# A change to a kernel

A Trainium2 kernel in Tile for eight cores. Each change is traced through the code before it is run; then its result is given, and at the end why.

## The inputs

From the reference program:

~~~python
kernel_name = 'mk_audio_tower_d1_tok_audfeat768_r4_2f3e78'
~~~

The reference program's inputs, by name, type and shape, before any split over the cores:

~~~text
x: bfloat16 [4, 750, 192]
L0_tok_gamma: bfloat16 [192]
L0_tok_beta: bfloat16 [192]
L0_tok_w: bfloat16 [192]
L0_tok_b: bfloat16 [1]
L0_attn_Wq: bfloat16 [192, 192]
L0_attn_Wk: bfloat16 [192, 192]
L0_attn_Wv: bfloat16 [192, 192]
L0_attn_Wproj: bfloat16 [192, 192]
L0_ffn_Wg: bfloat16 [192, 8]
L0_ffn_W1: bfloat16 [8, 192, 768]
L0_ffn_b1: bfloat16 [8, 768]
L0_ffn_W2: bfloat16 [8, 768, 192]
L0_ffn_b2: bfloat16 [8, 192]
~~~

## The kernel

This version passes the check below.

~~~python
import contextlib
import numpy as np
import ml_dtypes
import concourse.bass as bass
import concourse.tile as tile
from concourse import mybir
F32 = mybir.dt.float32
BF = mybir.dt.bfloat16
F16 = mybir.dt.float16
U32 = mybir.dt.uint32
OP = mybir.AluOpType
ACTF = mybir.ActivationFunctionType
NB, N, D, KEEP = 4, 750, 192, 525
PT, NCH = 125, 6
NH, HD = 12, 16
C = 528
Q = 264
E, DF, NM = 8, 768, 6
DG = D + 16
class Half:
    def __init__(self, name, j0, n, T, chunks):
        self.name, self.j0, self.n, self.T, self.TP, self.chunks = name, j0, n, T, n // T, chunks
HA = Half("A", 0, 128, 1, (0, 1))
HB = Half("B", 128, 136, 2, (2, 3, 4))
def input_shard_spec():
    return {"x": (("core_a", "core_b"), None, None)}
def _consts():
    bf = ml_dtypes.bfloat16
    fold = np.zeros((128, 128), np.float32)
    for k in range(128):
        for m in range(128):
            if k // 32 == m // 32 and k % 16 == m % 16:
                fold[k, m] = 1
    i2 = np.concatenate([np.eye(64), np.eye(64)], 0).astype(np.float32)
    perm = np.zeros((192, 384), np.float32)
    for h in range(NH):
        base = (h // 4) * 128 + (h % 4) * 32
        for d in range(HD):
            perm[h * 16 + d, base + d] = 1
            if d % 2 == 0:
                perm[h * 16 + d + 1, base + 16 + d] = -1
            else:
                perm[h * 16 + d - 1, base + 16 + d] = 1
    permk = np.zeros((128, 768), np.float32)
    permk[:96, :384] = perm[:96]
    permk[:96, 384:] = perm[96:]
    io8 = np.tile(np.arange(8, dtype=np.float32)[None], (128, 1))
    cb = np.concatenate([permk, fold, i2, io8], 1).astype(bf)
    tab = np.zeros((8, 128, 832), np.float16)
    cs = np.zeros((8, 128, C), np.float32)
    freq = 1.0 / 10000.0 ** (np.arange(8, dtype=np.float32) / 8)
    for pid in range(8):
        h = pid % 2
        pos = np.arange(C) ^ h
        tab[pid, :, :C] = pos
        cols = [np.arange(64), np.tile(np.arange(72), 3), np.tile(np.arange(8), 3)]
        tab[pid, :, C:] = pos[:128, None] <= (2 * np.concatenate(cols) + h)[None, :]
        ang = pos[None, :].astype(np.float32) * freq[:, None].astype(np.float32)
        for s in range(4):
            for d in range(16):
                cs[pid, 32 * s + d] = np.cos(ang[d // 2])
                cs[pid, 32 * s + 16 + d] = np.sin(ang[d // 2])
    return cb, tab, cs
def weave(*plan):
    for gen, k in plan:
        i = 0
        while k is None or i < k:
            if next(gen, "end") == "end":
                break
            i += 1
def run(gen):
    for _ in gen:
        pass
def kernel(tc, ins, outs):
    nc = tc.nc
    out = outs[0]
    cb_np, tab_np, cs_np = _consts()
    d_cb = nc.inline_tensor(cb_np, name="cst_bf")
    d_tab = nc.inline_tensor(tab_np, name="cst_tab")
    d_cs = nc.inline_tensor(cs_np, name="cst_cs")
    MM = nc.tensor.matmul
    st = contextlib.ExitStack()
    with st:
        con = st.enter_context(tc.sbuf_pool(name="con", bufs=1))
        wk = st.enter_context(tc.sbuf_pool(name="wk", bufs=1))
        ps = st.enter_context(tc.psum_pool(name="ps", bufs=1))
        def sbank(p, name):
            return ps.tile([p, 512], F32, name=name, tag="s", bufs=4)
        def bank(p, name, tag):
            return ps.tile([p, 512], F32, name=name, tag=tag, bufs=1)
        everyA = con.tile([HA.TP, 8, D], BF, name="everyA")
        everyB = con.tile([HB.TP, 2, 8, D], BF, name="everyB")
        xg = con.tile([PT, NCH, DG], BF, name="xg")
        x = xg[:, :, 0:D]
        xsrc = ins["x"][0].rearrange("(c p) d -> p c d", p=PT)
        nc.sync.dma_start(out=x[:, 0:3, :], in_=xsrc[:, 0:3, :])
        nc.scalar.dma_start(out=x[:, 3:6, :], in_=xsrc[:, 3:6, :])
        gcol = con.tile([96, 2, 2], BF, name="gcol")
        nc.sync.dma_start(out=gcol[:, 0, :], in_=ins["L0_tok_gamma"][:].rearrange("(k p) -> p k", p=96))
        nc.sync.dma_start(out=gcol[:, 1, :], in_=ins["L0_tok_w"][:].rearrange("(k p) -> p k", p=96))
        wgn = con.tile([96, 2, 8], BF, name="wgn")
        nc.sync.dma_start(out=wgn[:], in_=ins["L0_ffn_Wg"][:, :].rearrange("(k p) e -> p k e", p=96))
        pid = nc.sync.partition_id()
        cb = con.tile([128, cb_np.shape[1]], BF, name="cb")
        wqkv = {}
        for nm in ("Wk", "Wq", "Wv", "Wproj"):
            wqkv[nm] = con.tile([96, 2, D], BF, name=nm)
        def wload(nm):
            nc.sync.dma_start(out=wqkv[nm][:], in_=ins["L0_attn_" + nm][:, :].rearrange("(k p) d -> p k d", p=96))
        wload("Wk")
        nc.sync.dma_start(out=cb[:], in_=d_cb[:, :])
        tab = con.tile([128, 832], F16, name="tab")
        nc.sync.dma_start(out=tab[:], in_=d_tab[bass.ds(pid, 1), :, :].rearrange("a p f -> (a p) f"))
        wload("Wq")
        wload("Wv")
        cs = con.tile([128, C], F32, name="cs")
        nc.sync.dma_start(out=cs[:], in_=d_cs[bass.ds(pid, 1), :, :].rearrange("a p f -> (a p) f"))
        wload("Wproj")
        b2s = con.tile([128, D], BF, name="b2s")
        cwts = {H: con.tile([128, H.n], BF, name="cwt" + H.name) for H in (HA, HB)}
        w2 = con.tile([128, E, NM, D], BF, name="w2")
        w1q = con.tile([128, E, 3, 384], BF, name="w1q")
        b1r = con.tile([E * NM, 128], BF, name="b1r")
        b1t = con.tile([128, E * NM], F32, name="b1t")
        nc.sync.dma_start(out=b1r[:], in_=ins["L0_ffn_b1"][:, :].rearrange("e (m p) -> (e m) p", p=128))
        for g in range(4):
            for e in (2 * g, 2 * g + 1):
                for r in range(2):
                    nc.sync.dma_start(out=w1q[64 * r:64 * r + 64, e, :, :], in_=ins["L0_ffn_W1"][e].rearrange("(k p) f -> p k f", p=64)[:, :, 384 * r:384 * r + 384])
            for e in (2 * g, 2 * g + 1):
                nc.sync.dma_start(out=w2[:, e, :, :], in_=ins["L0_ffn_W2"][e].rearrange("(m p) d -> p m d", p=128))
        perm = cb[:96, 0:768].rearrange("p (k f) -> p k f", k=2)
        fold = cb[:, 768:896]
        i2 = cb[:, 896:960]
        iota8 = cb[:, 960:968]
        iota = tab[:PT, 0:C]
        mask = tab[:, C:C + 64]
        mask34 = tab[:, C + 64:C + 304]
        ident = con.tile([128, 128], BF, name="ident")
        nc.gpsimd.memset(ident[:], 0.0)
        nc.gpsimd.affine_select(out=ident[:], in_=ident[:], pattern=[[1, 128]], compare_op=OP.not_equal,
                                fill=1.0, base=0, channel_multiplier=-1)
        warm = con.tile([1, 8], F32, name="warm")
        nc.vector.memset(warm[:], 0.0)
        nc.scalar.activation(out=warm[:], in_=warm[:], func=ACTF.Erf)
        dummy = con.tile([128, 512], BF, name="dummy")
        nc.vector.memset(dummy[:], 0.0)
        onesb = con.tile([128, 128], BF, name="onesb")
        nc.vector.memset(onesb[:], 1.0)
        mones = con.tile([PT, 1], BF, name="mones")
        nc.vector.memset(mones[:], -1.0)
        mhalf = con.tile([128, NCH], F32, name="mhalf")
        nc.vector.memset(mhalf[:], -0.5)
        identf = con.tile([PT, PT], F32, name="identf")
        nc.gpsimd.tensor_copy(out=identf[:], in_=ident[:PT, :PT])
        rbase = con.tile([PT, NCH], F32, name="rbase")
        nc.gpsimd.iota(rbase[:], pattern=[[PT, NCH]], base=0, channel_multiplier=1, allow_small_or_imprecise_dtypes=True)
        tri = con.tile([PT, NCH, PT], BF, name="tri")
        nc.gpsimd.memset(tri[:], 1.0)
        nc.gpsimd.affine_select(out=tri[:, 0, :], in_=tri[:, 0, :], pattern=[[1, PT]], compare_op=OP.is_gt, fill=0.0, base=0, channel_multiplier=-1)
        vx = con.tile([128, 5, NH, 32], BF, name="vx")
        xn2s = {}
        for H in (HA, HB):
            xn2s[H] = con.tile([H.TP, H.T, 192], BF, name="xn2" + H.name)
        front = tc.manual_schedule(engines={mybir.EngineType.PE, mybir.EngineType.Activation, mybir.EngineType.DVE, mybir.EngineType.Pool})
        front.__enter__()
        pw = bank(128, "pwarm", "z")
        def busy(k):
            for _ in range(k):
                MM(pw[:], lhsT=dummy[:, 0:128], rhs=dummy[:], start=True, stop=True)
        busy(5)
        def heat(p, k, w=512):
            for _ in range(k):
                MM(p[:, 0:w], lhsT=dummy[:, 0:p.shape[0]], rhs=dummy[:, 0:w], start=True, stop=True)
        xt = con.tile([96, 2, N], BF, name="xt")
        gw32 = wk.tile([96, 2], F32, name="gw32")
        gwr = wk.tile([96, 2, 2], BF, name="gwr")
        bst = wk.tile([PT, NCH, 6], F32, name="bst")
        mv = wk.tile([PT, NCH, 2], F32, name="mv")
        for hf in range(2):
            p = [sbank(96, "pxt") for _ in range(2)]
            for c in range(3):
                for io in range(2):
                    MM(p[io][:, PT * c:PT * c + PT], lhsT=x[:, 3 * hf + c, 96 * io:96 * io + 96], rhs=ident[:PT, :PT], start=True, stop=True)
            for io in range(2):
                nc.scalar.copy(out=xt[:, io, 375 * hf:375 * hf + 375], in_=p[io][:, 0:375])
            for c in range(3):
                nc.vector.bn_stats(out=bst[:, 3 * hf + c, :], in_=x[:, 3 * hf + c, :])
            if hf == 0:
                nc.vector.tensor_tensor(out=gw32[:], in0=gcol[:, 0, :], in1=gcol[:, 1, :], op=OP.mult)
                nc.vector.tensor_copy(out=gwr[:, :, 0], in_=gw32[:])
                nc.vector.tensor_tensor(out=gwr[:, :, 1], in0=gw32[:], in1=gwr[:, :, 0], op=OP.subtract)
            busy(2)
        for c in range(NCH):
            nc.vector.bn_aggr(out=mv[:, c, :], in_=bst[:, c, :])
        pd = bank(PT, "pd", "m")
        for c in [NCH] + list(range(NCH)):
            for io in range(2):
                l = xt[:, io, PT * c:PT * c + PT] if c < NCH else onesb[:96, 0:PT]
                MM(pd[:, 2 * c:2 * c + 2], lhsT=l, rhs=gwr[:, io, :], start=(io == 0), stop=(io == 1))
        busy(4)
        ve = wk.tile([PT, NCH], F32, name="ve")
        nc.vector.tensor_scalar(out=ve[:], in0=mv[:, :, 1], scalar1=1e-5, scalar2=None, op0=OP.add)
        rv = wk.tile([PT, NCH], F32, name="rv")
        nc.vector.reciprocal(out=rv[:], in_=ve[:])
        dcp = wk.tile([PT, NCH + 1, 2], F32, name="dcp")
        nc.vector.tensor_copy(out=dcp[:].rearrange("p a b -> p (a b)"), in_=pd[:, 0:14])
        ds = wk.tile([PT, NCH + 1], F32, name="ds")
        nc.vector.tensor_tensor(out=ds[:], in0=dcp[:, :, 0], in1=dcp[:, :, 1], op=OP.add)
        nd = wk.tile([PT, NCH], F32, name="nd")
        nc.vector.scalar_tensor_tensor(out=nd[:], in0=mv[:, :, 0], scalar=ds[:, NCH:NCH + 1], in1=ds[:, 0:NCH], op0=OP.mult, op1=OP.subtract)
        dr = wk.tile([PT, NCH], F32, name="dr")
        nc.vector.scalar_tensor_tensor(out=dr[:], in0=nd[:], scalar=-1.0, in1=rv[:], op0=OP.mult, op1=OP.mult)
        ab = wk.tile([PT, NCH], F32, name="ab")
        nc.vector.scalar_tensor_tensor(out=ab[:], in0=nd[:], scalar=-1.0, in1=nd[:], op0=OP.mult, op1=OP.max)
        key = wk.tile([PT, NCH], F32, name="key")
        nc.vector.tensor_tensor(out=key[:], in0=ab[:], in1=dr[:], op=OP.mult)
        def split(dst, src):
            nc.vector.tensor_copy(out=dst[:, :, 0:8], in_=src)
            nc.vector.tensor_tensor(out=dst[:, :, 8:16], in0=src, in1=dst[:, :, 0:8], op=OP.subtract)
        pg = bank(96, "pg", "Y")
        for k in range(2):
            MM(pg[:, 0:8], lhsT=onesb[:96, 0:96], rhs=wgn[:, k, :], start=(k == 0), stop=(k == 1))
        wgc = wk.tile([96, 2, 8], F32, name="wgc")
        nc.vector.scalar_tensor_tensor(out=wgc[:], in0=pg[:, 0:8].unsqueeze(1).to_broadcast([96, 2, 8]), scalar=-1.0 / D, in1=wgn[:], op0=OP.mult, op1=OP.add)
        wgh = wk.tile([96, 2, 16], BF, name="wgh")
        split(wgh, wgc[:])
        wpt = con.tile([96, 2, DG], BF, name="wpt")
        rstd = wk.tile([PT, NCH], F32, name="rstd")
        nc.gpsimd.tensor_tensor(out=rstd[:], in0=ve[:], in1=mhalf[:PT, :], op=OP.pow)
        nmr = wk.tile([PT, NCH], F32, name="nmr")
        nc.gpsimd.tensor_tensor(out=nmr[:], in0=mv[:, :, 0], in1=rstd[:], op=OP.mult)
        nc.gpsimd.tensor_scalar(out=nmr[:], in0=nmr[:], scalar1=-1.0, scalar2=None, op0=OP.mult)
        nc.gpsimd.memset(vx[:], 1.0)
        nkey = wk.tile([PT, 1], F32, name="nkey")
        nc.vector.tensor_scalar(out=nkey[:], in0=key[:, 0:1], scalar1=-1.0, scalar2=None, op0=OP.mult)
        kps = [sbank(PT, "kps") for _ in range(2)]
        kv = [k[:, 0:3 * PT].rearrange("p (c b) -> p c b", b=PT) for k in kps]
        for c in reversed(range(NCH)):
            MM(kv[c // 3][:, c % 3, :], lhsT=key[:, c:c + 1].to_broadcast([PT, PT]), rhs=identf[:], start=True, stop=True)
        sbc = wk.tile([PT, NCH, PT], F32, name="sbc")
        xn = con.tile([PT, NCH, D], BF, name="xn")
        def norm(c):
            nc.scalar.activation(out=xn[:, c, :], in_=x[:, c, :], func=ACTF.Identity, bias=nmr[:, c:c + 1], scale=rstd[:, c:c + 1])
        norm(0)
        nc.scalar.copy(out=sbc[:, 3:6, :], in_=kv[1])
        nc.scalar.copy(out=sbc[:, 0:3, :], in_=kv[0])
        G = wk.tile([PT, NCH, NCH, PT], BF, name="G")
        acc = wk.tile([PT, NCH], F32, name="acc")
        acc0 = wk.tile([PT, 1], F32, name="acc0")
        nc.scalar.activation(out=G[:, 0, 2:NCH, :], in_=sbc[:, 2:NCH, :], func=ACTF.Sign, bias=nkey[:])
        nc.scalar.activation(out=G[:, 0, 2:NCH, :], in_=G[:, 0, 2:NCH, :], func=ACTF.Relu, accum_out=acc0[:])
        for c in reversed(range(NCH)):
            hi = NCH if c else 2
            if c == 0:
                nc.vector.tensor_tensor(out=rbase[:, 0:1], in0=rbase[:, 0:1], in1=acc0[:], op=OP.add)
            nc.vector.scalar_tensor_tensor(out=G[:, c, c:hi, :], in0=sbc[:, c:hi, :], scalar=key[:, c:c + 1], in1=tri[:, 0:hi - c, :],
                                           op0=OP.is_gt, op1=OP.mult, accum_out=acc[:, c:c + 1])
        for c in range(1, 3):
            norm(c)
        for c in range(3, NCH):
            nc.gpsimd.tensor_scalar(out=xn[:, c, :], in0=x[:, c, :], scalar1=rstd[:, c:c + 1], scalar2=nmr[:, c:c + 1], op0=OP.mult, op1=OP.add)
        nc.gpsimd.memset(b2s[:], 0.0)
        nc.sync.dma_start(out=b2s[0:8, :], in_=ins["L0_ffn_b2"][:, :])
        for H in (HA, HB):
            nc.gpsimd.memset(cwts[H][:], 0.0)
        def stack_w(nm):
            w = wqkv[nm]
            p = [sbank(96, "pw") for _ in range(2)]
            o = con.tile([96, 2, 384], BF, name="st" + nm)
            for io in range(2):
                for k in range(2):
                    MM(p[io][:, 0:384], lhsT=w[:, k, 96 * io:96 * io + 96], rhs=perm[:, k, :], start=(k == 0), stop=(k == 1))
                nc.scalar.copy(out=o[:, io, :], in_=p[io][:, 0:384])
            return o
        def transpose_w(nm, o, tag):
            p = bank(96, "pt" + nm, tag)
            for io in range(2):
                for k in range(2):
                    MM(p[:, 192 * io + 96 * k:192 * io + 96 * k + 96], lhsT=wqkv[nm][:, k, 96 * io:96 * io + 96], rhs=ident[:96, :96], start=True, stop=True)
            nc.scalar.copy(out=o, in_=p[:, 0:384].rearrange("p (a b) -> p a b", a=2))
        wks = stack_w("Wk")
        wqs = stack_w("Wq")
        pr = bank(PT, "pr", "m")
        def count(c, c2, first=False):
            MM(pr[:, c2:c2 + 1], lhsT=G[:, c, c2, :], rhs=mones[:], start=first, stop=False, skip_group_check=True)
        for c in (5, 4, 3, 2):
            for c2 in range(c, NCH):
                count(c, c2, c == 5)
        wvt = con.tile([96, 2, D], BF, name="wvt")
        transpose_w("Wv", wvt[:], "h")
        transpose_w("Wproj", wpt[:, :, 0:D], "Y")
        for c2 in range(2, NCH):
            count(0, c2)
        for c2 in range(1, NCH):
            count(1, c2)
        count(0, 0)
        count(0, 1)
        busy(2)
        rb = wk.tile([PT, NCH], F32, name="rb")
        nc.vector.tensor_tensor(out=rb[:], in0=acc[:], in1=rbase[:], op=OP.add)
        rank = wk.tile([PT, NCH], F32, name="rank")
        nc.vector.tensor_tensor(out=rank[:], in0=pr[:, 0:NCH], in1=rb[:], op=OP.add)
        P = con.tile([PT, NCH, C], BF, name="P")
        for lo, hi in ((0, 256), (256, C)):
            for c in range(NCH):
                nc.vector.tensor_scalar(out=P[:, c, lo:hi], in0=iota[:, lo:hi], scalar1=rank[:, c:c + 1], scalar2=None, op0=OP.is_equal)
        front.__exit__(None, None, None)
        xnt = con.tile([96, 2, C], BF, name="xnt")
        kt = con.tile([128, 3, 640], BF, name="kt")
        nc.gpsimd.memset(kt[:, :, C:640], 0.0)
        qt = con.tile([128, 3, Q], BF, name="qt")
        def permute(H):
            c0, nc_ = 2 * H.j0, 2 * H.n
            if H is HA:
                p = [sbank(96, "px") for _ in range(2)]
                for c, io in [(c, io) for c in range(4) for io in range(2)] + [(4, 0), (5, 0), (4, 1), (5, 1)]:
                    MM(p[io][:, 0:nc_], lhsT=xn[:, c, 96 * io:96 * io + 96], rhs=P[:, c, c0:c0 + nc_], start=(c == 0), stop=(c == NCH - 1))
                nc.scalar.copy(out=xnt[:, 0, c0:c0 + nc_], in_=p[0][:, 0:nc_])
                nc.scalar.copy(out=xnt[:, 1, c0:c0 + nc_], in_=p[1][:, 0:nc_])
                return
            p = [bank(96, "px", "m"), bank(96, "px", "h")]
            for io in range(2):
                for c in range(NCH):
                    MM(p[io][:, 0:nc_], lhsT=xn[:, c, 96 * io:96 * io + 96], rhs=P[:, c, c0:c0 + nc_], start=(c == 0), stop=(c == NCH - 1))
                    if c == 2:
                        yield
                nc.scalar.copy(out=xnt[:, io, c0:c0 + nc_], in_=p[io][:, 0:nc_])
                yield
        def qkv(H):
            c0, nc_, n = 2 * H.j0, 2 * H.n, H.n
            def values():
                pv = bank(128, "pvv", "Y" if H is HA else "z")
                for i, c in enumerate(H.chunks[:2]):
                    for io in range(2):
                        MM(pv[:, D * i:D * i + D], lhsT=xnt[:, io, 128 * c:128 * c + 128], rhs=wvt[:, io, :], start=(io == 0), stop=(io == 1))
                if H is HB:
                    p4 = bank(128, "pv4", "m")
                    for io in range(2):
                        MM(p4[0:16, 0:D], lhsT=xnt[:, io, 512:528], rhs=wvt[:, io, :], start=(io == 0), stop=(io == 1))
                    iv = nc.vector.tensor_copy(out=vx[0:16, 4, :, 0:16], in_=p4[0:16, 0:D].rearrange("p (h d) -> p h d", h=NH))
                    behind(iv, SA["eq"])
                    yield
                for i, c in enumerate(H.chunks[:2]):
                    j = nc.scalar.copy(out=vx[:, c, :, 0:16], in_=pv[:, D * i:D * i + D].rearrange("p (h d) -> p h d", h=NH))
                    if H is HB:
                        behind(j, SB["w32b"])
                if H is HA:
                    yield
            p = sbank(128, "pqa") if H is HA else bank(128, "pqa", "z")
            for j in range(3):
                for io in range(2):
                    MM(p[:, n * j:n * j + n], lhsT=wqs[:, io, 128 * j:128 * j + 128], rhs=xnt[:, io, c0:c0 + nc_:2], start=(io == 0), stop=(io == 1))
            qa = wk.tile([128, 3, n], BF, name="qa", tag="qa", bufs=2)
            iqa = nc.vector.tensor_tensor(out=qa[:], in0=p[:, 0:3 * n].rearrange("p (a b) -> p a b", a=3),
                                    in1=cs[:, c0:c0 + nc_:2].unsqueeze(1).to_broadcast([128, 3, n]), op=OP.mult)
            if H is HB:
                behind(iqa, SA["yn"])
            yield
            for j in range(3):
                p = bank(128, "pk", "Y") if H is HB and j == 0 else sbank(128, "pk")
                for io in range(2):
                    MM(p[:, 0:nc_], lhsT=wks[:, io, 128 * j:128 * j + 128], rhs=xnt[:, io, c0:c0 + nc_], start=(io == 0), stop=(io == 1))
                SB["kt"] = nc.vector.tensor_tensor(out=kt[:, j, c0:c0 + nc_], in0=p[:, 0:nc_], in1=cs[:, c0:c0 + nc_], op=OP.mult)
            yield
            pf = bank(128, "pq", "z")
            MM(pf[:, 0:3 * n], lhsT=fold, rhs=qa[:].rearrange("p a b -> p (a b)"), start=True, stop=True)
            nc.scalar.copy(out=qt[:, :, H.j0:H.j0 + n], in_=pf[:, 0:3 * n].rearrange("p (a b) -> p a b", a=3))
            yield
            yield from values()
            yield
        def router():
            rt = bank(PT, "rt", "h")
            rs.append(rt)
            for k in range(2):
                for ko in range(2):
                    MM(rt[:96, 32 + 16 * k:48 + 16 * k], lhsT=wqkv["Wproj"][:, ko, 96 * k:96 * k + 96], rhs=wgh[:, ko, :], start=(ko == 0), stop=(ko == 1))
            for c in range(NCH):
                for io in range(2):
                    MM(rt[:, 128 + 16 * c:144 + 16 * c], lhsT=xt[:, io, PT * c:PT * c + PT], rhs=wgh[:, io, :], start=(io == 0), stop=(io == 1))
                if c == 1:
                    yield
            yield
        rs = []
        def router_terms():
            pr = rs[0]
            wpg = wk.tile([96, 2, 8], F32, name="wpg")
            nc.vector.reduce_sum(out=wpg[:], in_=pr[:96, 32:64].rearrange("p (k s e) -> p k e s", k=2, s=2), axis=mybir.AxisListType.X)
            split(wpt[:, :, D:DG], wpg[:])
            xwg = wk.tile([PT, NCH, 8], F32, name="xwg")
            nc.vector.reduce_sum(out=xwg[:], in_=pr[:, 128:224].rearrange("p (k s e) -> p k e s", k=NCH, s=2), axis=mybir.AxisListType.X)
            split(xg[:, :, D:DG], xwg[:])
        def behind(inst, first):
            tc.add_manual_dep(inst.ins, first.ins.name, mybir.DependencyInfo(mybir.DependencyClass.NoSync, mybir.DependencyReason.DATA), reason="order")
        def attention(H, S):
            n = H.n
            last = H.chunks[-1]
            todo = [(cs, sp) for cs in ([(0,), (1,)] if H is HA else [(0,), (1,), (2,), (3, 4)]) for sp in range(2)]
            def geo(c):
                q0 = max(H.j0, 64 * c)
                return q0, H.j0 + n - q0, (128 if c < 4 else 16)
            def weights(cs, sps, full):
                slots = [2 * sp + s for sp in sps for s in range(2)]
                p = {s: sbank(128, "psc") for s in slots}
                o = 0
                for c in cs:
                    q0, m, nk = geo(c)
                    for j in range(3):
                        for s in slots:
                            MM(p[s][:, o:o + m], lhsT=kt[32 * s:32 * s + 32, j, 128 * c:128 * c + 128], rhs=qt[32 * s:32 * s + 32, j, q0:q0 + m], start=True, stop=True)
                        o += m
                w32s = []
                for s in slots:
                    w32 = wk.tile([128, o], F32, name="w32", tag="w32", bufs=8)
                    i = nc.scalar.activation(out=w32[:], in_=p[s][:, 0:o], func=ACTF.Erf, scale=0.25)
                    if H is HB and full and s:
                        behind(i, S["w32b"])
                    if s == 1:
                        S["w32"] = i
                    S["w32b"] = i
                    w32s.append(w32)
                return [(cs, w32s[i:i + 2]) for i in range(0, len(slots), 2)]
            def finish(cs, w32s):
                ws = []
                for w32 in w32s:
                    todo_ = []
                    if len(cs) == 2:
                        w = wk.tile([128, 240], BF, name="w", tag="w", bufs=12)
                        todo_.append(nc.vector.scalar_tensor_tensor(out=w[:], in0=w32[:], scalar=1.0, in1=mask34, op0=OP.add, op1=OP.mult))
                        ws.append({3: w[:, 0:216].rearrange("p (a b) -> p a b", a=3), 4: w[:, 216:240].rearrange("p (a b) -> p a b", a=3)})
                    else:
                        c = cs[0]
                        q0, m, nk = geo(c)
                        dg = min(64, m) if 64 * c >= H.j0 else 0
                        w = wk.tile([128, 3, m], BF, name="w", tag="w", bufs=12)
                        v = w32[:].rearrange("p (a b) -> p a b", a=3)
                        if m > dg:
                            eng = nc.gpsimd if w32 is w32s[1] and (H is HA or c == 2) else nc.vector
                            i = eng.tensor_scalar(out=w[:, :, dg:m], in0=v[:, :, dg:m], scalar1=1.0, scalar2=None, op0=OP.add)
                            if eng is nc.vector:
                                todo_.append(i)
                        if dg:
                            todo_.append(nc.vector.scalar_tensor_tensor(out=w[:, :, 0:dg], in0=v[:, :, 0:dg], scalar=1.0,
                                                                        in1=mask.unsqueeze(1).to_broadcast([128, 3, dg]), op0=OP.add, op1=OP.mult))
                        ws.append({c: w[:]})
                    if "after" in S:
                        for i in todo_:
                            behind(i, S["after"])
                return cs, ws
            def av(c, ws):
                if "Y" not in S:
                    S["Y"] = bank(128, "Y", "Y")
                Y = S["Y"]
                q0, m, nk = geo(c)
                for j in range(3):
                    for sl in range(4):
                        MM(Y[32 * sl:32 * sl + 32, j * n + q0 - H.j0:j * n + n], lhsT=vx[:nk, c, 4 * j + sl, :], rhs=ws[sl][c][:nk, j, :],
                           start=(c == 0 and j == 0), stop=(c == last), tile_position=(0, 32 * sl), skip_group_check=True)
            held = []
            kept = []
            def score(keep=False, full=False):
                if todo:
                    cs, sp = todo.pop(0)
                    if full:
                        todo.pop(0)
                    kept.extend(weights(cs, (0, 1) if full else (sp,), full))
                    if not keep:
                        late()
            def late():
                while kept:
                    held.append(finish(*kept.pop(0)))
            def mix():
                if len(held) >= 2:
                    (cs, wa), (_, wb) = held.pop(0), held.pop(0)
                    for c in cs:
                        av(c, wa + wb)
            return score, mix, late
        def chain_begin(H, S):
            T, TP = H.T, H.TP
            h = bank(TP, "hps", "h")
            S["h"] = h
            for t in range(T):
                for c in range(NCH):
                    a = 2 * (H.j0 + t)
                    MM(h[:, DG * t:DG * t + DG], lhsT=P[:, c, a:a + 2 * T * (TP - 1) + 1:2 * T], rhs=xg[:, c, :],
                       start=(t == 0 and c == 0), stop=False, skip_group_check=True)
                yield
        def chain(H, S, heats):
            T, TP, n, nm = H.T, H.TP, H.n, H.name
            Y = S["Y"]
            ysb = wk.tile([128, 3, n], BF, name="ysb" + nm)
            nc.scalar.copy(out=ysb[:].rearrange("p a b -> p (a b)"), in_=Y[:, 0:3 * n])
            yield
            pt = [bank(TP, "pty", "m" if t == 0 else "Y") for t in range(T)]
            heat(pt[0], heats[0])
            for t in range(T):
                for j in range(3):
                    MM(pt[t][:, 128 * j:128 * j + 128], lhsT=ysb[:, j, t::T], rhs=ident[:], start=True, stop=True)
            den = wk.tile([TP, T, NH], F32, name="den" + nm)
            pv = [pt[t][:, 0:384].rearrange("p (h x) -> p h x", x=32) for t in range(T)]
            for t in range(T):
                nc.vector.tensor_scalar(out=den[:, t, :], in0=pv[t][:, :, 16], scalar1=1e-6, scalar2=None, op0=OP.max)
            rec = wk.tile([TP, T, NH], F32, name="rec" + nm)
            nc.vector.reciprocal(out=rec[:], in_=den[:])
            yn = wk.tile([TP, T, D], BF, name="yn" + nm)
            for t in range(T):
                S["yn"] = nc.vector.tensor_tensor(out=yn[:, t, :].rearrange("p (h d) -> p h d", h=NH), in0=pv[t][:, :, 0:16],
                                        in1=rec[:, t, :].unsqueeze(2).to_broadcast([TP, NH, 16]), op=OP.mult)
            yield
            p = bank(96, "pyt", "m")
            heat(p, heats[1])
            for k in range(2):
                for t in range(T):
                    o = n * k + TP * t
                    MM(p[:, o:o + TP], lhsT=yn[:, t, 96 * k:96 * k + 96], rhs=ident[:TP, :TP], start=True, stop=True)
            yt = wk.tile([96, 2, n], BF, name="yt" + nm)
            nc.scalar.copy(out=yt[:].rearrange("p a b -> p (a b)"), in_=p[:, 0:2 * n])
            yield
            h = S["h"]
            for t in range(T):
                for k in range(2):
                    MM(h[:, DG * t:DG * t + DG], lhsT=yt[:, k, TP * t:TP * t + TP], rhs=wpt[:, k, :], start=False, stop=(k == 1), skip_group_check=True)
            bs = wk.tile([TP, T, 6], F32, name="bs" + nm)
            mv2 = wk.tile([TP, T, 2], F32, name="mv2" + nm)
            for t in range(T):
                ibs = nc.vector.bn_stats(out=bs[:, t, :], in_=h[:, DG * t:DG * t + D])
                if H is HA:
                    behind(ibs, SB["kt"])
            for t in range(T):
                nc.vector.bn_aggr(out=mv2[:, t, :], in_=bs[:, t, :])
            ve2 = wk.tile([TP, T], F32, name="ve2" + nm)
            nc.vector.tensor_scalar(out=ve2[:], in0=mv2[:, :, 1], scalar1=1e-5, scalar2=None, op0=OP.add)
            rs2 = wk.tile([TP, T], F32, name="rs2" + nm)
            nc.gpsimd.tensor_tensor(out=rs2[:], in0=ve2[:], in1=mhalf[:TP, 0:T], op=OP.pow)
            hv = h[:, 0:DG * T].rearrange("p (t c) -> p t c", t=T)
            lg = wk.tile([TP, T, 8], F32, name="lg" + nm)
            nc.vector.reduce_sum(out=lg[:], in_=hv[:, :, D:DG].rearrange("p t (s e) -> p t e s", s=2), axis=mybir.AxisListType.X)
            hsb = con.tile([TP, T, D], F32, name="hsb" + nm)
            S["hsb"] = hsb
            nc.scalar.copy(out=hsb[:], in_=hv[:, :, 0:D])
            m8 = wk.tile([TP, T, 8], F32, name="m8" + nm)
            ix = wk.tile([TP, T, 8], U32, name="ix" + nm)
            for t in range(T):
                nc.vector.max(out=m8[:, t, :], in_=lg[:, t, :])
            for t in range(T):
                nc.vector.max_index(out=ix[:, t, :], in_max=m8[:, t, :], in_values=lg[:, t, :])
            df = wk.tile([TP, T], F32, name="df" + nm)
            nc.vector.tensor_tensor(out=df[:], in0=m8[:, :, 0], in1=m8[:, :, 1], op=OP.subtract)
            ixf = wk.tile([TP, T, 2], F32, name="ixf" + nm)
            nc.vector.tensor_copy(out=ixf[:], in_=ix[:, :, 0:2])
            eq = wk.tile([TP, T, 2, 8], F32, name="eq" + nm)
            S["eq"] = nc.vector.tensor_tensor(out=eq[:], in0=ixf[:].unsqueeze(3).to_broadcast([TP, T, 2, 8]),
                                    in1=iota8[:TP, :].unsqueeze(1).unsqueeze(1).to_broadcast([TP, T, 2, 8]), op=OP.is_equal)
            dz = wk.tile([TP, T], F32, name="dz" + nm)
            idz = nc.vector.tensor_tensor(out=dz[:], in0=df[:], in1=rs2[:], op=OP.mult)
            if H is HA:
                yield
            sg = wk.tile([TP, 2, T], F32, name="sg" + nm)
            isg = nc.scalar.activation(out=sg[:, 0, :], in_=dz[:], func=ACTF.Sigmoid)
            if H is HA:
                behind(isg, SB["w32"])
            isg2 = nc.scalar.activation(out=sg[:, 1, :], in_=dz[:], func=ACTF.Sigmoid, scale=-1.0)
            behind(isg2, isg)
            xn2 = xn2s[H]
            for t in range(T):
                ixn = nc.vector.tensor_scalar(out=xn2[:, t, 0:192], in0=hsb[:, t, :], scalar1=mv2[:, t, 0:1], scalar2=rs2[:, t:t + 1], op0=OP.subtract, op1=OP.mult)
                behind(ixn, idz)
            cwa = wk.tile([TP, T, 2, 8], F32, name="cwa" + nm)
            cw = wk.tile([TP, T, 8], BF, name="cw" + nm)
            nc.vector.tensor_tensor(out=cwa[:], in0=eq[:], in1=sg[:].rearrange("p i t -> p t i").unsqueeze(3).to_broadcast([TP, T, 2, 8]), op=OP.mult)
            nc.vector.tensor_tensor(out=cw[:], in0=cwa[:, :, 0, :], in1=cwa[:, :, 1, :], op=OP.add)
            yield
            dg = con.tile([TP, T, E, TP], BF, name="dg" + nm)
            for e0 in range(0, E, 2):
                eng = nc.vector if e0 == 0 else nc.gpsimd
                i = eng.tensor_tensor(out=dg[:, :, e0:e0 + 2, :], in0=cw[:, :, e0:e0 + 2].unsqueeze(3).to_broadcast([TP, T, 2, TP]),
                                  in1=ident[:TP, :TP].unsqueeze(1).unsqueeze(1).to_broadcast([TP, T, 2, TP]), op=OP.mult)
                if e0 == 0:
                    S["dg"] = i
            if True:
                p = bank(128, "pxq", "m" if H is HB else "Y")
                for kh in range(3):
                    for t in range(T):
                        for c in range(2):
                            MM(p[64 * c:64 * c + 64, n * kh + TP * t:n * kh + TP * t + TP], lhsT=xn2[:, t, 64 * kh:64 * kh + 64],
                               rhs=ident[:TP, :TP], start=True, stop=True, tile_position=(0, 64 * c), skip_group_check=True)
                xq = con.tile([128, 3, n], BF, name="xq" + nm)
                S["xq"] = xq
                nc.scalar.copy(out=xq[:].rearrange("p a b -> p (a b)"), in_=p[:, 0:3 * n])
                gb = con.tile([128, E, n], BF, name="gb" + nm)
                S["gb"] = gb
                if H is HA:
                    yield
                for e0, e1, tag in ((0, 3, "Y"), (3, 6, "m"), (6, 8, "Y")) if H is HB else [(e, e + 2, "m") for e in range(0, E, 2)]:
                    p = bank(128, "pgb", tag)
                    for t in range(T):
                        o = p[:, 0:n * (e1 - e0)].rearrange("p (e b) -> p e b", b=n)[:, :, TP * t:TP * t + TP]
                        MM(o, lhsT=onesb[:TP, :], rhs=dg[:, t, e0:e1, :], start=True, stop=True)
                    nc.vector.tensor_copy(out=gb[:, e0:e1, :].rearrange("p e b -> p (e b)"), in_=p[:, 0:n * (e1 - e0)])
                    if e0 == 0 and H is HA:
                        MM(p[:, 256:256 + E * NM], lhsT=b1r[:], rhs=ident[:E * NM, :E * NM], start=True, stop=True, skip_group_check=True)
                        nc.vector.tensor_copy(out=b1t[:], in_=p[:, 256:256 + E * NM])
                    if e1 < E:
                        yield
            p = sbank(8, "pct") if H is HA else bank(8, "pct", "h")
            for t in range(T):
                MM(p[:, TP * t:TP * t + TP], lhsT=cw[:, t, :], rhs=ident[:TP, :TP], start=True, stop=True)
            S["cwt"] = cwts[H]
            nc.vector.tensor_copy(out=cwts[H][0:8, :], in_=p[:, 0:n])
            yield
        def moe(H, S):
            T, TP, n, nm = H.T, H.TP, H.n, H.name
            hsb = S["hsb"]
            hT = {}
            def down(e):
                h = hT[e]
                if e == 0:
                    S["z"] = bank(128, "z", "z")
                    S["zb"] = S["z"][:, n:2 * n] if H is HA else bank(128, "zb", "h")[:, 0:n]
                z, zb = S["z"], S["zb"]
                for g in range(0, NM, 2):
                    for m, d in ((g, 0), (g, 1), (g + 1, 0), (g + 1, 1), (g, 2), (g + 1, 2)):
                        o = 64 * (d if d < 2 else m % 2)
                        zz = z[o:o + 64, 0:n] if d < 2 else zb[o:o + 64, :]
                        MM(zz, lhsT=w2[:, e, m, 64 * d:64 * d + 64], rhs=h[:, m, :], start=(e == 0 and m == 0 and (d < 2 or H is HB)) or (e == 0 and m == 1 and d == 2 and H is HB), stop=False,
                           tile_position=(0, o), skip_group_check=True)
                    if g < 4:
                        yield
            def up_b(e):
                p = [sbank(128, "hp") for _ in range(2)]
                hr = wk.tile([128, NM, n], BF, name="hR", tag="hR", bufs=2)
                h = wk.tile([128, NM, n], BF, name="hG", tag="hG", bufs=6)
                for m in range(3):
                    for k in range(3):
                        for c in range(2):
                            for r in range(2):
                                o = 128 * m + 64 * c
                                MM(p[r][64 * c:64 * c + 64, n * m:n * m + n], lhsT=w1q[64 * r:64 * r + 64, e, k, o:o + 64], rhs=S["xq"][64 * r:64 * r + 64, k, :],
                                   start=(m == 0 and k == 0), stop=(k == 2), tile_position=(64 * r, 64 * c), skip_group_check=True)
                    if m < 2:
                        yield
                nc.scalar.activation(out=hr[:, 3, :], in_=p[1][:, 0:n], func=ACTF.Relu, bias=b1t[:, NM * e + 3:NM * e + 4])
                for m in range(3):
                    nc.scalar.activation(out=hr[:, m, :], in_=p[0][:, n * m:n * m + n], func=ACTF.Relu, bias=b1t[:, NM * e + m:NM * e + m + 1])
                for m in range(1, 3):
                    b = b1t[:, NM * e + 3 + m:NM * e + 4 + m]
                    nc.vector.tensor_scalar(out=hr[:, 3 + m, :], in0=p[1][:, n * m:n * m + n], scalar1=b, scalar2=0.0, op0=OP.add, op1=OP.max)
                for q in range(2):
                    nc.vector.tensor_tensor(out=h[:, 3 * q:3 * q + 3, :], in0=hr[:, 3 * q:3 * q + 3, :], in1=S["gb"][:, e, :].unsqueeze(1).to_broadcast([128, 3, n]), op=OP.mult)
                hT[e] = h
            if H is HB:
                for e in range(0, E, 2):
                    yield from up_b(e)
                    yield
                    yield from up_b(e + 1)
                    yield
                    if e:
                        yield from down(e - 2)
                        yield
                        yield from down(e - 1)
                        yield
                yield from down(E - 2)
                z, zb = S["z"], S["zb"]
                for d in range(3):
                    o = 64 * (d % 2)
                    zz = z[o:o + 64, 0:n] if d < 2 else zb[o:o + 64, :]
                    MM(zz, lhsT=b2s[:, 64 * d:64 * d + 64], rhs=S["cwt"][:], start=False, stop=True, tile_position=(0, o), skip_group_check=True)
                yield "z"
                zs = wk.tile([128, 2, n], BF, name="zs" + nm)
                nc.scalar.copy(out=zs[:, 0, :], in_=z[:, 0:n])
                nc.vector.tensor_copy(out=zs[:, 1, :], in_=zb)
                fin = con.tile([TP, T, D], BF, name="fin" + nm)
                S["fin"] = fin
                for t in range(T):
                    tt = slice(TP * t, TP * t + TP)
                    for i, (lo, hi) in enumerate([(0, 128), (128, D)]):
                        p = bank(TP, "pf", "m" if i == 0 else "Y") if t == 0 else sbank(TP, "pf")
                        for m in range(NM):
                            MM(p[:, lo:hi], lhsT=hT[E - 1][:, m, tt], rhs=w2[:, E - 1, m, lo:hi], start=(m == 0), stop=False, skip_group_check=True)
                        MM(p[:, lo:hi], lhsT=zs[:, i, tt], rhs=i2 if i else ident[:], start=False, stop=True, skip_group_check=True)
                        nc.vector.tensor_tensor(out=fin[:, t, lo:hi], in0=p[:, lo:hi], in1=hsb[:, t, lo:hi], op=OP.add)
                yield
                return
            yield from up_b(0)
            yield
            yield from up_b(1)
            yield
            for e in range(2, E):
                yield from up_b(e)
                yield
                yield from down(e - 2)
                yield
            yield from down(E - 2)
            yield
            if H is HA:
                yield from down(E - 1)
            z, zb = S["z"], S["zb"]
            for d in range(3):
                o = 64 * (d % 2)
                zz = z[o:o + 64, 0:n] if d < 2 else zb[o:o + 64, :]
                MM(zz, lhsT=b2s[:, 64 * d:64 * d + 64], rhs=S["cwt"][:], start=False, stop=True, tile_position=(0, o), skip_group_check=True)
            yield "z"
            zs = wk.tile([128, 2, n], BF, name="zs" + nm)
            nc.scalar.copy(out=zs[:, 0, :], in_=z[:, 0:n])
            nc.vector.tensor_copy(out=zs[:, 1, :], in_=zb)
            yield
            fin = con.tile([TP, T, D], BF, name="fin" + nm)
            S["fin"] = fin
            for t in range(T):
                tt = slice(TP * t, TP * t + TP)
                p = bank(TP, "pf", "mY"[t])
                for i, (lo, hi) in enumerate([(0, 128), (128, D)]):
                    if H is HB:
                        if i == 1:
                            p = bank(TP, "pf", "h") if t else sbank(TP, "pf")
                        for m in range(NM):
                            MM(p[:, lo:hi], lhsT=hT[E - 1][:, m, tt], rhs=w2[:, E - 1, m, lo:hi], start=(m == 0), stop=False, skip_group_check=True)
                    MM(p[:, lo:hi], lhsT=zs[:, i, tt], rhs=i2 if i else ident[:], start=(H is HA and i == 0), stop=True, skip_group_check=True)
                    if H is HB:
                        nc.vector.tensor_tensor(out=fin[:, t, lo:hi], in0=p[:, lo:hi], in1=hsb[:, t, lo:hi], op=OP.add)
                if H is HA:
                    nc.vector.tensor_tensor(out=fin[:, t, :], in0=p[:, 0:D], in1=hsb[:, t, :], op=OP.add)
            yield
        with tc.collective(replica_groups=[list(range(8))], shared_outs=[everyA[:], everyB[:]], sems=5) as cc:
            SA, SB = {}, {}
            middle = tc.manual_schedule(engines={mybir.EngineType.PE})
            middle.__enter__()
            run(permute(HA))
            rg = router()
            next(rg)
            pB, qA, qB = permute(HB), qkv(HA), qkv(HB)
            warmer = []
            def newheat(tag):
                warmer.append(bank(128, "heat", tag))
            def onheat():
                heat(warmer[-1], 1)
            atz = []
            def up_to_z():
                if not atz and next(mA) == "z":
                    atz.append(1)
            def latew():
                SB["after"] = SA["dg"]
                late()
                del SB["after"]
            def go(*gens):
                for g in gens:
                    if callable(g):
                        g()
                    else:
                        next(g, None)
            PA, VA, _ = attention(HA, SA)
            PB, VB, late = attention(HB, SB)
            cA, cB = chain(HA, SA, (0, 0, 0, 0)), chain(HB, SB, (0, 0, 0, 0))
            mA = moe(HA, SA)
            hA, hB = chain_begin(HA, SA), chain_begin(HB, SB)
            steps = {"a": cA, "b": cB, "p": pB, "t": qA, "q": qB, "S": PA, "W": VA, "P": PB, "V": VB, "M": up_to_z, "r": lambda: (next(rg), router_terms()), "g": hA, "h": hB, "n": lambda: newheat("m"), "N": lambda: newheat("Y"), "K": lambda: PB(True), "F": lambda: PB(True, True), "w": latew, "d": onheat}
            for one in ("tttttSrSppSSppWWagaqqaqaFaqhaKhwPqaMMMaVPMMMVPMMMaPMMMVaPMMMMMVb"
                        "MbMMMMMMbMMMbMMMMMMMMMMMMMMMbMMMb"):
                with tc.high_priority(200) if one in "abW" else contextlib.nullcontext():
                    go(steps[one])
            run(cA)
            mb = moe(HB, SB)
            for _ in range(3):
                next(mb)
            with tc.high_priority(200):
                next(cB)
            for _ in range(3):
                next(mb)
            while not atz:
                up_to_z()
            with tc.high_priority(400):
                next(mA)
            for _ in range(6):
                next(mb)
            run(mA)
            run(cB)
            inc = cc.remote_dma_broadcast_einops(everyA[:], SA["fin"][:, 0, :], remote_sem=cc.sems[0], repeat="R p f -> S p R f")
            for _ in range(8):
                next(mb)
            cc.wait_inc(cc.sems[0], inc, acquire=[everyA[:]])
            nc.sync.dma_start(out=out[:, 0:256, :].rearrange("b (p h) d -> p b (h d)", h=2), in_=everyA[:].rearrange("p (b h) d -> p b (h d)", h=2))
            run(mb)
            incs = [cc.remote_dma_broadcast_einops(everyB[:, t, :, lo:hi], SB["fin"][:, t, lo:hi], remote_sem=cc.sems[1 + i], repeat="R p f -> S p R f")
                    for i, (t, lo, hi) in enumerate([(0, 0, 128), (0, 128, D), (1, 0, 128), (1, 128, D)])]
            middle.__exit__(None, None, None)
            for i in range(2):
                cc.wait_inc(cc.sems[1 + i], incs[i], acquire=[everyB[:, 0]])
            src = lambda t: everyB[0:67, t].rearrange("p (b h) d -> p b (h d)", h=2)
            dst = out[:, 256:524, :].rearrange("b (p t h) d -> t p b (h d)", t=2, h=2)
            nc.sync.dma_start(out=dst[0], in_=src(0))
            nc.gpsimd.dma_start(out=out[:, 524, :].unsqueeze(0), in_=everyB[67:68, 0, 0:8:2, :])
            for i in range(2, 4):
                cc.wait_inc(cc.sems[1 + i], incs[i], acquire=[everyB[:, 1]])
            nc.scalar.dma_start(out=dst[1], in_=src(1))
~~~

## The check

Each version is built for the chip and then run in the instruction-level simulator with its race detector on. The run must end, and the outputs must be finite and agree with the reference within bounds. A version can fail by a data race, a semaphore race, a deadlock, NaN or inf, wrong values, a read of memory that it has not written, or a refusal by the build. The simulator fills memory that was never written with NaN and refuses most reads of bytes that still belong to an earlier tile. Tile gives a tile its slot at its first write; tiles of one tag take their slots in the order in which the code first writes them, while other ready work may be reordered; a deadlock over slots is found when the kernel is built.

## Change 1, to the kernel above

~~~diff
--- before.py
+++ after.py
@@ -596,10 +596,10 @@
                     for t in range(T):
                         o = p[:, 0:n * (e1 - e0)].rearrange("p (e b) -> p e b", b=n)[:, :, TP * t:TP * t + TP]
                         MM(o, lhsT=onesb[:TP, :], rhs=dg[:, t, e0:e1, :], start=True, stop=True)
-                    nc.vector.tensor_copy(out=gb[:, e0:e1, :].rearrange("p e b -> p (e b)"), in_=p[:, 0:n * (e1 - e0)])
                     if e0 == 0 and H is HA:
                         MM(p[:, 256:256 + E * NM], lhsT=b1r[:], rhs=ident[:E * NM, :E * NM], start=True, stop=True, skip_group_check=True)
                         nc.vector.tensor_copy(out=b1t[:], in_=p[:, 256:256 + E * NM])
+                    nc.vector.tensor_copy(out=gb[:, e0:e1, :].rearrange("p e b -> p (e b)"), in_=p[:, 0:n * (e1 - e0)])
                     if e1 < E:
                         yield
             p = sbank(8, "pct") if H is HA else bank(8, "pct", "h")
@@ -754,8 +754,8 @@
             mA = moe(HA, SA)
             hA, hB = chain_begin(HA, SA), chain_begin(HB, SB)
             steps = {"a": cA, "b": cB, "p": pB, "t": qA, "q": qB, "S": PA, "W": VA, "P": PB, "V": VB, "M": up_to_z, "r": lambda: (next(rg), router_terms()), "g": hA, "h": hB, "n": lambda: newheat("m"), "N": lambda: newheat("Y"), "K": lambda: PB(True), "F": lambda: PB(True, True), "w": latew, "d": onheat}
-            for one in ("tttttSrSppSSppWWagaqqaqaFaqhaKhwPqaMMMaVPMMMVPMMMaPMMMVaPMMMMMVb"
-                        "MbMMMMMMbMMMbMMMMMMMMMMMMMMMbMMMb"):
+            for one in ("tttttSrSppSSppWWagaqqaqaFaqhaKhwPqMMMaVPMMMVPMMMaMMMVaPMMMPMMMVMMMVb"
+                        "aMbMMMMMMbMMMbMMMMMMMMMMMMMMMbMMMb"):
                 with tc.high_priority(200) if one in "abW" else contextlib.nullcontext():
                     go(steps[one])
             run(cA)
~~~

### Trace

1. The diff has two hunks.
   - In `chain`, the `tensor_copy` into `gb[:, e0:e1, :]` moves below the `if e0 == 0 and H is HA` block. This touches bank tag "m", `gb` and `b1t`.
   - The step string is rewritten, which moves `a`, `M`, `P` and `V` relative to one another. It changes when `cA`, `mA`, `PB` and `VB` emit code. It touches `gb`, `b1t`, `cwt`, the "s", "m", "Y" and "z" tags, and the `todo` and `held` lists.

2. Hunk one. For HA, n = 128 and each pair of experts fills columns 0..255 of `p`. The transpose of `b1r` fills columns 256..303 with `start=True`. Does that start spoil columns 0..255 before they are copied? The Trainium skill's PSUM page says a first matmul clears only the written-bits of the bank, not its data, and no later matmul accumulates onto those columns. The copy still reads finished sums, and both reads come before the tile is given up. Harmless.

3. Yields of `chain(HA)`, counted by hand.
   - a1 emits `ysb`, a2 `yn`, a3 `yt`, and a4 runs through `dz`.
   - a5 emits `sg`, `xn2` and `cw`.
   - a6 emits `dg`, `pxq`, `xq`, sets `S["gb"] = gb`, then stops at `if H is HA: yield`.
   - a7 fills `gb[:, 0:2]` and `b1t`, a8 fills `gb[:, 2:4]`, and a9 fills `gb[:, 4:6]`.
   - a10 fills `gb[:, 6:8]` and `cwts`.

4. Yields of `moe(HA)`. M1 enters `up_b(0)` with m = 0 and M2 does m = 1. M3 does m = 2 and then falls through to `nc.scalar.activation(out=hr[:, 3, :], ..., bias=b1t[:, NM * e + 3:NM * e + 4])`, and after that to the products with `S["gb"][:, e, :]`. M4..M6 are `up_b(1)`, M7..M9 `up_b(2)`, M10..M12 `down(0)`, M13..M15 `up_b(3)`, M16..M18 `down(1)` and M19..M21 `up_b(4)`.

5. Old string: after `aKhwPq` (a6) come `a` (a7), `MMM`, `a` (a8), then `VPMMM` and `VPMMM`. So a7 is emitted before M3, and a8 before M9.

6. New string: `WWagaqqaqaFaqha` contains six `a`s, so a6 is the last of them. `KhwPq` follows, then `MMM`, and only then `a` (a7). Is `b1t` written anywhere before M3? It is created as `con.tile([128, E * NM], F32, name="b1t")`, with no memset and no DMA. `b1r` is loaded, but it is another tile. The only writer is `nc.vector.tensor_copy(out=b1t[:], in_=p[:, 256:256 + E * NM])` in a7. Thus M3 names `b1t[:, 0:6]` before any write to it.

7. Does reordering rescue it? Dependencies follow the order of emission. M3's read comes first, so the later write is ordered behind the read rather than ahead of it. `tc.high_priority(200)` on `a` changes priority among ready work, not that edge.

8. `gb` has the same fault. M3 reads `S["gb"][:, 0, :]` with `gb` set by a6 but its first copy in a7. M9 reads `gb[:, 2, :]`, while a8 comes only after the second `VPMMM`, so M9 is early too. M6 reads `gb[:, 1, :]` after a7 and is sound. M15 reads expert 3 after a8, and M21 reads expert 4 after a9; both are sound. `xq` exists from a6.

9. Do the attention lists for HB balance? `todo` holds 8. `F` pops 2, `K` pops 1 and the five `P` pop 5. `w` makes `held` 3 and the first `P` makes it 4. V1 leaves 2, P 3, V2 1, P 2, V3 0, P 1, P 2, V4 0. The fifth `V` finds fewer than 2 and does nothing. No `av` is lost.

10. `a10` now stands after the first `b`. The `b2s` matmul in `mA` reads `cwts[HA]` only after `down(7)`, far later, so that order holds.

11. Ranking: the early reads of `b1t` and `gb` occur on every schedule, because emission order fixes them. M3 is the first, reading a bias tile that nothing has yet written. The forecast is a read of never-written memory. NaN spreading through `hr` is the second-best label for the same fault; no race or slot cycle was found before it.

Verdict before the run: it reads memory that it has not written, or goes out of bounds (chance of passing: 2 in 100).

### Result

The version read memory that it had not written, or went out of bounds.

~~~text
concourse.bass_interp.WorkerFailure: Worker process crashed during simulation: 1 (exit code 1), 2 (exit code 1), 3 (exit code 1), 4 (exit code 1), 5 (exit code 1), 6 (exit code 1), 7 (exit code 1), 8 (exit code 1)
Worker 1 raised RuntimeError: Attempt to read data for sbuf tensor b1t_135 (id: 24) accessed memory that's uninitialized
(The other workers' errors are in this exception's `raised`, and on stderr.)
~~~

## Trying a fix

Steps 6 to 8 found this fault: `b1t_135`, reported by worker 1, is the bias tile that M3 reads before a7 writes it. A repair must supply a7 before M3 and a8 before M9, because experts 0 and 2 of `gb` have the same slip.

~~~diff
--- before.py
+++ after.py
@@ -755,5 +755,5 @@
             hA, hB = chain_begin(HA, SA), chain_begin(HB, SB)
             steps = {"a": cA, "b": cB, "p": pB, "t": qA, "q": qB, "S": PA, "W": VA, "P": PB, "V": VB, "M": up_to_z, "r": lambda: (next(rg), router_terms()), "g": hA, "h": hB, "n": lambda: newheat("m"), "N": lambda: newheat("Y"), "K": lambda: PB(True), "F": lambda: PB(True, True), "w": latew, "d": onheat}
-            for one in ("tttttSrSppSSppWWagaqqaqaFaqhaKhwPqMMMaVPMMMVPMMMaMMMVaPMMMPMMMVMMMVb"
+            for one in ("tttttSrSppSSppWWagaqqaqaFaqhaKhwPqaMMMaVPMMMVPMMMMMMVaPMMMPMMMVMMMVb"
                         "aMbMMMMMMbMMMbMMMMMMMMMMMMMMMbMMMb"):
                 with tc.high_priority(200) if one in "abW" else contextlib.nullcontext():
~~~

One `a` moves ahead of the first `MMM`: a7 now precedes M3, a8 M9, a9 M21 and a10 M33, so every `b1t` and `gb` read follows its write. `P`, `V` and `M` keep the change's order. The string holds 49 `M`, so `z` arrives at M48 and the last is idle. The remaining risk is a slot wait around tags "m" or "s"; counting found none. Chance of passing: 88 in 100.

The patched version passed the check.

The run confirms that the reads of `b1t` and `gb` now follow their writes; the patched version was not run on a chip. The patch cures the fault and keeps the change's order of `P`, `V` and `M`. It gives up the later places of a7 and a8. a7 just before M3 and a8 just before M9 would also do by the count. The swapped copies passed with it, but no run tested them alone.

## Why change 1 failed

The code decides the case: dependencies follow the order of emission, so a read emitted before its only producer has nothing to wait for. In the first kernel `PqaMMMa` put the seventh `a` ahead of the third `M`, and the eighth ahead of the ninth. That string was the only protection, since no other line ties cA to mA at these reads. A chip would be harmed: ScalarE would add whatever bytes the bias tile held.

The trace in hindsight. The forecast was right, and step 6 decided it. Recounted, step 3's ten cA steps, step 4's three `M` per `up_b` or `down`, and step 9's `held` counts agree with the code. Step 8's second fault follows from the same order, but the first error stopped the run before it could show. The patched version has neither: its seventh and eighth `a` precede the third and ninth `M`. Step 2's finding on the swapped copies fits the passing run, which kept that hunk.

To carry over. When a change moves letters in a string that interleaves generators, count each generator's yields and check that every tile's writer is emitted before its first reader, including side outputs such as a bias written inside one particular step.
